# A change to a kernel

A Trainium2 kernel in raw Bass. Each change is traced through the code before it is run; then its result is given, and at the end why.

## The inputs

From the reference program:

~~~python
kernel_name = 'mk_decoder_preln_d1_seqx_r8_1b7959'
~~~

The reference program's inputs, by name, type and shape:

~~~text
x: float32 [128, 64, 128]
ctx_1024: float32 [128, 64, 128]
L0_attn_wq: float32 [128, 128]
L0_attn_bq: float32 [128]
L0_attn_wk: float32 [128, 128]
L0_attn_bk: float32 [128]
L0_attn_wv: float32 [128, 128]
L0_attn_bv: float32 [128]
L0_attn_wo: float32 [128, 128]
L0_attn_bo: float32 [128]
L0_xattn_Wq: float32 [128, 128]
L0_xattn_bq: float32 [128]
L0_xattn_Wk: float32 [128, 128]
L0_xattn_bk: float32 [128]
L0_xattn_Wv: float32 [128, 128]
L0_xattn_bv: float32 [128]
L0_xattn_Wo: float32 [128, 128]
L0_xattn_bo: float32 [128]
L0_ffn_norm_scale: float32 [128]
L0_ffn_w_router: float32 [8, 128]
L0_ffn_w_up: float32 [8, 512, 128]
L0_ffn_w_down: float32 [8, 128, 256]
~~~

## The kernel

This version passes the check below. Parts that the changes do not touch are left out, as marked.

~~~python
from contextlib import ExitStack
import math
import concourse.bass as bass
from concourse import mybir
F32, BF16 = mybir.dt.float32, mybir.dt.bfloat16
I32, U32 = mybir.dt.int32, mybir.dt.uint32
ALU = mybir.AluOpType
ACT = mybir.ActivationFunctionType
AX = mybir.AxisListType
P = 128
B, L, E, H = 128, 64, 128, 16
D = E // H
T = B * L
NT = T // P
GT = 4
NG = NT // GT
GW = GT * P
NE, HID, TOPK = 8, 256, 2
# ... lines 19 to 22 left out
XS = NXI // 2
# ... lines 24 to 29 left out
DEST, EXPERT, GATE, SLOPE, MEAN = E, E + 1, E + 3, E + 5, E + 6
# ... lines 31 to 48 left out
HALF = E // 2
def need(eng, sem, count):
    if not (isinstance(count, int) and count <= 0):
        eng.wait_ge(sem, count)
def bcast_rows(ap, rows, first, width):
    return bass.AP(ap.tensor, first, [[0, rows], [1, width]])
def build(nc, x, ctx_t, ctx_r, wqkv_p, b_all, wo, wq2, wk2, wv2t, wo2, bq2, bk2, bv2, scale, w_router, w_experts,
          tri, stri, ident, iota, dest, walk, place, late_in, out):
    with ExitStack() as ctx:
        def sb(name, shape, dt=F32):
            return ctx.enter_context(nc.sbuf_tensor(name, shape, dt))
# ... lines 60 to 67 left out
        wqkv = sb("wqkv", [P, 3 * E])
        wo_s, wq2_s, wk2_s, wv2t_s, wo2_s = (sb(n, [P, E]) for n in ("wo_s", "wq2_s", "wk2_s", "wv2t_s", "wo2_s"))
        bq2_s, bk2_s, bv2_s, scale_s = sb("bq2_s", [P, 1]), sb("bk2_s", [P, 1]), sb("bv2_s", [P, 1]), sb("scale_s", [P, 1])
        q_shift, wkk = sb("q_shift", [P, 3]), sb("wkk", [P, E + 1])
        wvo_s, bv2_wide = sb("wvo_s", [P, E]), sb("bv2_wide", [P, P])
        wr_s = sb("wr_s", [P, NE])
        w_s = sb("w_s", [P, NE * W_E])
# ... lines 75 to 81 stand in the diff
        tile2 = sb("tile2", [P, NT], BF16)
        walk_s = sb("walk_s", [P, (NTAB + 1) * NPAIR + 3])
        sums_of = walk_s[:, 0:NTAB * NPAIR].rearrange("p (m c) -> p m c", m=NTAB)
        pair_of = walk_s[:, NTAB * NPAIR:(NTAB + 1) * NPAIR]
# ... lines 86 to 91 left out
        ones3 = sb("ones3", [P, P], BF16)
# ... lines 93 to 95 left out
        vo_f, vo_r, vo_a, vo_b = (sb(f"vo_{n}", [3, E]) for n in ("f", "r", "a", "b"))
# ... lines 97 to 103 left out
        xh = sb("xh", [P, GT, E])
        xT = sb("xT", [P, GW])
        ex, rl = [sb(f"ex{i}", [P, 2 * E]) for i in range(2)], [sb(f"rl{i}", [P, 2 * E]) for i in range(2)]
        v8 = [sb(f"v8_{i}", [P, E]) for i in range(2)]
        qk = [sb(f"qk{i}", [P, GT, 2 * E]) for i in range(2)]
# ... lines 109 to 111 left out
        outer = [shared[:, i * D * E:(i + 1) * D * E] for i in range(GT)]
        R = sb("R", [P, (D + 1) * E])
        num = [sb(f"num{i}", [P, GT, E]) for i in range(2)]
        zq = sb("zq", [P, GT * E])
        den = sb("den", [P, GT * H])
        on = sb("on", [P, GT, E])
        oT = sb("oT", [P, GW])
# ... lines 119 to 123 left out
        x2T, k2T = sb("x2T", [P, GW]), sb("k2T", [P, GW])
        ct = [sb(f"ct{i}", [P, GW]) for i in range(2)]
# ... lines 126 to 195 left out
        silu = [[shared[:, LATE + k * HID:LATE + (k + 1) * HID] for k in (2 * i, 2 * i + 1)] for i in range(2)]
        hid = [[sb(f"hid{i}_{k}", [P, HID]) for k in range(2)] for i in range(2)]
        w_tile = [[ct[i][:], u[i][:].rearrange("p t e -> p (t e)")] for i in range(2)]
        eq, gt = [sb(f"eq{i}", [P, 2, TOPK]) for i in range(2)], [sb(f"gt{i}", [P, 2]) for i in range(4)]
# ... lines 200 to 209 stand in the diff
        bias_ch = sem("bias_ch")
        setup, padded = sem("setup"), sem("padded")
        x_in = sems("x_in", 2)
        ct_in = sems("ct_in", 2)
# ... lines 214 to 216 left out
        a_tr, a_xT, a_proj, a_pev, a_f, a_outer = (sem(n) for n in ("a_tr", "a_xT", "a_proj", "a_pev", "a_f", "a_outer"))
        b_run, b_mul, b_red = sem("b_run"), sem("b_mul"), sem("b_red")
        b_keys, b_dots = sem("b_keys"), sem("b_dots")
        c_den, c_rden, c_on, c_tr, c_oT, c_y, c_x1, c_st, c_mv, c_ve, c_rs = (
            sem(n) for n in ("c_den", "c_rden", "c_on", "c_tr", "c_oT", "c_y", "c_x1", "c_st", "c_mv", "c_ve", "c_rs"))
        d_xh, d_tr, d_xT, d_k, d_kT, d_gram, d_gd = (
            sem(n) for n in ("d_xh", "d_tr", "d_xT", "d_k", "d_kT", "d_gram", "d_gd"))
        w_mean, w_ch, kk_ch, kk_mm, kk_w = (sem(n) for n in ("w_mean", "w_ch", "kk_ch", "kk_mm", "kk_w"))
# ... lines 225 to 228 left out
        fold_wide, fold_mm, fold_w, fold_ch = (sem(n) for n in ("fold_wide", "fold_mm", "fold_w", "fold_ch"))
# ... lines 230 to 248 left out
        b_o2 = bias3[:, E:2 * E]
        b_vo = vo3[:].unsqueeze(1).broadcast_to([P, GT, E])
        def settle(eng):
            eng.sem_inc(settled, 1)
# ... lines 253 to 280 left out
        def expert_stage(n, i, shift):
            j, m = n + shift, NXI + n + shift
            if i is None:
                return (j, m - XS, m % NX, m // NX) if -XS <= j < NT else None
            return UNROLL * i + j, UNROLL * i + m - XS, m % NX, UNROLL // NX * i + m // NX
        def items_of(i, j):
            return (1,) if i is None and j == -XS else (0, 1)
        def new_pair(j):
            return [((2 * (j + XS) + h) % NX, (2 * (j + XS) + h) // NX) for h in range(2)]
        def expert_of(load, packs, n, i, shift, h):
            at = n if i is None else UNROLL * i + n
# ... lines 292 to 306 left out
        dyn = bass.ds
        block = ctx.enter_context(nc.Block())
        @block.sync
        def _(sp):
            def x_load(i):
                for k in range(2):
                    need(sp, x_in[k], i * 16)
                    sp.dma_start(X[:, bass.ds((2 * i + k) * GT, GT), :],
                                 x[:, bass.ds((2 * i + k) * GT, GT), :]).then_inc(x_in[k], 16)
            x_load(0)
            n_w = 0
            for dst, src in ((wqkv[:], wqkv_p), (id_s[:], ident), (b_wide, bcast_rows(b_all, P, 0, 3 * E)),
                             (bias_f, bcast_rows(b_all, 3, 3 * E, NBIAS))):
# ... lines 320 to 326 stand in the diff
                n_w += 16
            assert n_w == N_W
            with sp.Fori(1, NG // 2) as i:
                x_load(i)
            for k in range(2):
                sp.dma_start(ct[k][:], ctx_t[:, k * GW:(k + 1) * GW]).then_inc(ct_in[k], 16)
            def gram_store(g, p, r):
                sp.wait_ge(d_gd, g + 1)
                settle(sp)
                need(sp, gram_out[p], 16 * r)
                sp.dma_start(bass.AP(gram_d.tensor, g * (GT * P * 2 * L), [[2 * L, P], [P * 2 * L, GT], [1, 2 * L]]),
                             gd[p][:].rearrange("p t a b -> p t (a b)")).then_inc(gram_out[p], 16)
            def gram_and_context(i):
                for k in range(2):
                    g, p, r = grp(k, i)
                    gram_store(g, p, r)
                    sp.wait_ge(d_k, g + 1)
                    sp.dma_start(ct[p][:], ctx_t[:, bass.ds((g + 2) * GW, GW)]).then_inc(ct_in[p], 16)
            def diagonals(first, last):
# ... lines 346 to 348 left out
                sp.dma_start(diag[a:a + n], bass.AP(gram_d.tensor, a * L * 2 * L, [[L * 2 * L, n], [2 * L + 1, L], [1, L]])
# ... lines 350 to 356 left out
            def ctx_load(g, p, r):
                sp.dma_start(ct[p][:], ctx_r[:, dyn(g * GW, GW)]).then_inc(ct_in[p], 16)
            for g in (NG - 2, NG - 1):
                if g == NG - 1:
                    sp.wait_ge(d_k, NG)
                    for early in range(2):
                        ctx_load(*grp(early))
                sp.wait_ge(d_gd, g + 1)
                for h in range(2 if g < NG - 1 else 1):
                    first_b = (g - DIAG_PARTS[-1][1]) * 2 * GT + h
                    sp.dma_start(bass.AP(gram_t.tensor, first_b * PITCH, [[2 * L, L], [2 * PITCH, GT], [1, 2 * L]]),
# ... lines 368 to 408 left out
        def _(pool):
# ... lines 410 to 412 left out
            pool.memset(ones3[:], 1.0).then_inc(setup, 1)
# ... lines 414 to 429 left out
            def features(g, p, r, k):
# ... lines 431 to 435 left out
                nc.gpsimd.tensor_tensor(qk[p][:, k, :], ex[k % 2][:], rl[k % 2][:], ALU.add).then_inc(a_f, 1)
            def outer_product(g, p, r, k):
                t = GT * g + k
                pool.wait_ge(a_f, t + 1)
                pool.wait_ge(a_pev, 3 * t + 3)
# ... lines 441 to 443 left out
                nc.gpsimd.tensor_tensor(
                    outer[k].rearrange("p (h e d) -> p h e d", h=H, e=D), vv.unsqueeze(3).broadcast_to([P, H, D, D]),
                    kk.unsqueeze(2).broadcast_to([P, H, D, D]), ALU.mult).then_inc(a_outer, 1)
# ... lines 447 to 495 left out
            def gather(m):
# ... lines 497 to 503 left out
                nc.gpsimd.indirect_dma_start(xg[q], None, xs_d[:, :], bass.IndirectOffsetOnAxis(ap=rows, axis=0)
                                             ).then_inc(xg_in[q], 16)
            def write_rows(j):
                q = j % NX
                pool.wait_ge(x_y, XS + j + 1)
                settle(pool)
                nc.gpsimd.indirect_dma_start(
                    out[:, :], bass.IndirectOffsetOnAxis(ap=xg[(NXI + j) % NX][:, DEST:DEST + 1].bitcast(U32), axis=0),
                    yg[q], None).then_inc(yg_out[q], 16)
            pool.wait_ge(xs_out, 16 * NG)
            pool.wait_ge(r_idx, 1)
            settle(pool)
# ... lines 516 to 519 left out
            for j in range(NT):
                if j + AHEAD < NT:
                    gather(NXI + j + AHEAD)
                write_rows(j)
            for q in range(NX):
# ... lines 525 to 542 stand in the diff
                act.wait_ge(b_dots, 2 * g + 2)
                nc.scalar.activation(den[:], den[:], ACT.Copy, bias=ATT_EPS).then_inc(c_den, 1)
            def negative_mean(g, p, mv, mv_sem, mr, mr_sem):
                act.wait_ge(mv_sem, GT * g + GT)
                nc.scalar.activation(mr[:], mv[p][:, :, 0], ACT.Copy, scale=-1.0).then_inc(mr_sem, 1)
            def norm(g, p, rs, rs_sem, mr, mr_sem, nb, nb_sem, dst, dst_sem, own=GT):
                act.wait_ge(rs_sem, g + 1)
                act.wait_ge(mr_sem, g + 1)
                for k in range(own):
                    nc.scalar.activation(nb[p][:, k:k + 1], mr[:, k:k + 1], ACT.Copy, bias=1.0, scale=rs[p][:, k:k + 1]).then_inc(nb_sem, 1)
                for k in range(own):
                    act.wait_ge(nb_sem, GT * g + k + 1)
                    nc.scalar.activation(dst[:, k, :], X[:, bass.ds(GT * g + k, 1), :].rearrange("p a b -> p (a b)"),
                                         ACT.Identity, bias=nb[p][:, k:k + 1], scale=rs[p][:, k:k + 1]).then_inc(dst_sem, 1)
            def slot(n, i):
# ... lines 558 to 564 stand in the diff
                if a1:
                    a_evac_xT(*a1)
                if d:
                    negative_mean(d[0], d[1], mv_c, c_mv, mr_c, c_mr)
                if a1:
                    a_evac_proj(*a1, 0)
                if c:
                    act.wait_ge(c_tr, c[0] + 1)
                    need(act, c_y, c[0])
                    nc.scalar.activation(oT[:], bank[5][:], ACT.Copy).then_inc(c_oT, 1)
                if a1:
                    a_evac_proj(*a1, 1)
                if d:
                    g, p, r = d
                    need(act, d_tr, g)
                    norm(g, p, rs_c, c_rs, mr_c, c_mr, nb_c, c_nb, xh2, d_xh, GT // 2 if i is None and g == NG - 1 else GT)
# ... lines 581 to 587 stand in the diff
                    a_evac_proj(*a1, 2)
                if b:
                    denominators(*b)
                if a0:
                    g, p, r = a0
                    need(act, a_tr, g)
                    negative_mean(g, p, mv_a, a_mv, mr_a, a_mr)
                    norm(g, p, rs_a, a_rs, mr_a, a_mr, nb_a, a_nb, xh, a_xh)
                if a1:
                    a_evac_proj(*a1, 3)
                if d:
# ... lines 599 to 601 left out
                    nc.scalar.activation(gd[p][:], bank[6][:, 0:GT * L].rearrange("p (t l) -> p t l", t=GT)
                                         .unsqueeze(2).broadcast_to([P, GT, 2, L]), ACT.Copy, scale=1.0 / E).then_inc(d_gd, 1)
            slots(act, slot)
            act.wait_ge(d_gd, NG)
            first_b = (NG - 1 - DIAG_PARTS[-1][1]) * 2 * GT + 1
            act.dma_start(bass.AP(gram_t.tensor, first_b * PITCH, [[2 * L, L], [2 * PITCH, GT], [1, 2 * L]]),
                          gd[(NG - 1) % 2][L:2 * L].rearrange("p t a b -> p t (a b)")).then_inc(gram_out[(NG - 1) % 2], 16)
            def copy_u(g):
# ... lines 610 to 612 left out
                nc.scalar.activation(u_of(g).rearrange("p t e -> p (t e)") if g < PRE - 2 else
                                     u[g % 2][:].rearrange("p t e -> p (t e)"), bank[g % 2][:], ACT.Copy).then_inc(e_u, 1)
# ... lines 615 to 617 left out
            nc.scalar.activation(prob[:], scores[:], ACT.Exp, bias=neg_max[:, 0:1]).then_inc(prob_e, 1)
# ... lines 619 to 622 left out
            for g in range(2):
                src = bass.AP(prob_d.tensor, g * (GT * 2 * 2 * L) + (2 * L + 1), [[1, L], [2 * 2 * L, GT], [1, L]])
                act.dma_start(circ[g][L:2 * L, :, L:2 * L], src).then_inc(circ_in[g], 16)
            copy_u(PRE - 1)
            def cross_slot(n):
# ... lines 628 to 632 left out
                if f:
# ... lines 634 to 636 left out
                    nc.scalar.activation(xrT[:], bank[3][:], ACT.Copy).then_inc(f_xT, 1)
# ... lines 638 to 646 left out
            def rows_of(g):
                act.wait_ge(e_nb, g + 1)
                for t in range(GT * g, GT * g + GT):
                    nc.scalar.activation(xs[:, t, 0:E], X[:, t, :], ACT.Identity, bias=nb_e[:, t:t + 1],
                                         scale=rs_e[:, 0, t:t + 1]).then_inc(f_xr, 1)
            def clear(g):
# ... lines 653 to 655 left out
                nc.scalar.activation(X[:, GT * g:GT * g + GT, :].rearrange("p t e -> p (t e)"),
                                     zero[:, 0:1].broadcast_to([P, GW]), ACT.Copy).then_inc(cleared, 1)
            cross_slots(cross_slot)
            for b in range(NT // NSORT):
                act.wait_ge(o_tile, b + 1)
                need(act, o_mm, b - 1)
                nc.scalar.activation(is_row[b % 2][:, :, 0], is_tile[b % 2], ACT.Copy, scale=row_of).then_inc(o_part, 1)
            packs_act = [None, None]
            def expert_slot(n, i):
# ... lines 665 to 667 left out
                if xt:
# ... lines 669 to 673 left out
                    nc.scalar.activation(xgT[p][:, cols], bank[0][:, cols], ACT.Copy, scale=scale_s[:, 0:1]).then_inc(x_xT, 1)
                if xt and (i is not None or xt[0] >= 0):
                    j, t, q, r = xt
                    act.wait_ge(x_up, 2 * t - 2)
                    nc.scalar.activation(w_tile[n % 2][0], w_s[:, dyn(held[0] * W_E, 2 * HID)], ACT.Copy).then_inc(x_wa, 1)
                for h in range(2):
# ... lines 680 to 685 left out
                    if h == 0 and xt and (i is not None or xt[0] >= 0):
                        nc.scalar.activation(w_tile[n % 2][1][:, 0:HID], w_s[:, dyn(held[1] * W_E, HID)], ACT.Copy).then_inc(x_wa, 1)
                if own and (i is not None or own[0] >= 0):
# ... lines 689 to 691 left out
                    nc.scalar.activation(xl[p], xg[q][:, 0:E], ACT.Identity, scale=xg[q][:, SLOPE:SLOPE + 1],
                                         bias=xg[q][:, MEAN:MEAN + 1]).then_inc(x_xl, 1)
            expert_slots(act, expert_slot)
        @block.vector
        def _(dve):
            def fold_projection():
# ... lines 698 to 701 left out
                nc.vector.scalar_tensor_tensor(wqkv[:], b_wide, 1.0 / E, wqkv[:], ALU.mult, ALU.add).then_inc(w_ch, 1)
            def fold_queries():
                nc.vector.tensor_reduce(q_shift[:, 0:1], wq2_s[:], AX.X, ALU.add).then_inc(kk_ch, 1)
# ... lines 705 to 709 left out
                nc.vector.tensor_scalar(wq2_s[:], wq2_s[:], q_shift[:, 2:3], None, ALU.add).then_inc(kk_ch, 1)
            def split_biases():
                n = 0
                def step(ins):
                    nonlocal n
                    n += 1
                    ins.then_inc(bias_ch, 1)
                    dve.wait_ge(bias_ch, n)
                step(nc.vector.tensor_copy(bias_p[0][:], bias_f))
                step(nc.vector.tensor_tensor(bias_r, bias_f, bias_p[0][:], ALU.subtract))
                step(nc.vector.tensor_copy(bias_p[1][:], bias_r))
                step(nc.vector.tensor_tensor(bias_a, bias_r, bias_p[1][:], ALU.subtract))
                step(nc.vector.tensor_copy(bias_p[2][:], bias_a))
                step(nc.vector.tensor_scalar(bias_b, bias_p[0][:], id_s[0:3, 0:1], None, ALU.mult))
                step(nc.vector.scalar_tensor_tensor(bias_r, bias_p[1][:], id_s[0:3, 1:2], bias_b, ALU.mult, ALU.add))
                dve.wait_ge(padded, 2)
                step(nc.vector.scalar_tensor_tensor(bias3[0:3, :], bias_p[2][:], id_s[0:3, 2:3], bias_r, ALU.mult, ALU.add))
            def stats(g, p, st, st_sem, mv, mv_sem, seen, per_group):
                need(dve, mv_sem, GT * g)
                settle(dve)
                for k in range(GT):
                    nc.vector.bn_stats(st[:, k, :], X[:, bass.ds(GT * g + k, 1), :].rearrange("p a b -> p (a b)")
                                       ).then_inc(st_sem, 1)
            def moments(g, p, st, st_sem, mv, mv_sem, seen, per_group):
                dve.wait_ge(st_sem, GT * g + GT)
                need(dve, seen, per_group * (g - 1))
                settle(dve)
# ... lines 737 to 745 left out
            def times_q(g, p, r, k):
                t = GT * g + k
                need(dve, b_red, t)
                dve.wait_ge(b_run, t + 1)
# ... lines 750 to 756 stand in the diff
                dve.wait_ge(b_mul, t + 1)
                if k == 0:
                    need(dve, c_on, g - 1)
                nc.vector.tensor_reduce(num[p][:, k, :], R[:, 0:D * E].rearrange("p (x d) -> p x d", d=D), AX.X, ALU.add
                                        ).then_inc(b_red, 1)
# ... lines 762 to 769 stand in the diff
                nc.vector.tensor_reduce(den[:], zq[:].rearrange("p (x d) -> p x d", d=D), AX.X, ALU.add).then_inc(b_dots, 1)
            def split_fold():
                dve.wait_ge(fold_mm, 1)
                n = 0
                def step(ins):
                    nonlocal n
# ... lines 776 to 782 stand in the diff
                step(nc.vector.tensor_tensor(vo_a[:], vo_r[:], vo_p[1][:], ALU.subtract))
                step(nc.vector.tensor_copy(vo_p[2][:], vo_a[:]))
                step(nc.vector.tensor_scalar(vo_b[:], vo_p[0][:], id_s[0:3, 0:1], None, ALU.mult))
                step(nc.vector.scalar_tensor_tensor(vo_r[:], vo_p[1][:], id_s[0:3, 1:2], vo_b[:], ALU.mult, ALU.add))
# ... lines 787 to 793 stand in the diff
                need(dve, c_tr, g)
                dve.wait_ge(b_red, GT * g + GT)
                nc.vector.tensor_tensor(
                    on[:].rearrange("p t (h d) -> p (t h) d", h=H), num[p][:].rearrange("p t (h d) -> p (t h) d", h=H),
                    rden.unsqueeze(2).broadcast_to([P, GT * H, D]), ALU.mult).then_inc(c_on, 1)
            def add_attention(g, p, r):
                dve.wait_ge(c_y, g + 1)
                dve.wait_ge(a_xh, GT * g + GT)
                xg = X[:, bass.ds(GT * g, GT), :]
                nc.vector.tensor_tensor(xg, xg, bank[6][:].rearrange("p (t e) -> p t e", t=GT), ALU.add
                                        ).then_inc(c_x1, 1)
            def slot(n, i):
# ... lines 806 to 816 stand in the diff
                    dve.wait_ge(x_in[p], 16 * r + 16)
                    stats(g, p, st_a, a_st, mv_a, a_mv, a_nb, GT)
                if b:
                    sum_heads(*b, 1)
# ... lines 821 to 823 left out
                if i is None and n == FIRST:
                    fold_projection()
                    split_biases()
                if i is None and n == -1:
                    dve.wait_ge(w_in, N_W)
                    nc.vector.tensor_copy(bv2_wide[:], bv2_s[:, 0:1].broadcast_to([P, P])).then_inc(fold_wide, 1)
                    fold_queries()
                if i is None and n == NG:
                    split_fold()
                if b:
                    times_q(*b, 2)
                if c:
                    add_attention(*c)
                if b:
                    sum_heads(*b, 2)
                if c:
                    dve.wait_ge(c_x1, c[0] + 1)
                    stats(c[0], c[1], st_c, c_st, mv_c, c_mv, c_nb, GT)
                if b:
                    times_q(*b, 3)
# ... lines 844 to 850 stand in the diff
            nc.vector.tensor_copy(xs[:, :, DEST:DEST + 1].bitcast(U32), dest_s[:].unsqueeze(2)).then_inc(s_gate, 1)
            nc.vector.tensor_scalar(wr_s[:], wr_s[:], scale_s[:, 0:1], None, ALU.mult).then_inc(setup, 1)
            nc.vector.tensor_copy(stri_b[:], stri_s[:]).then_inc(setup, 1)
            nc.vector.tensor_scalar(select[:, 0:NT], iota_s[:, 0:NT], tile_of_row, row_weight, ALU.is_equal, ALU.mult).then_inc(setup, 1)
# ... lines 855 to 861 left out
            def last_rows(g, p):
                half = slice(GT // 2, GT)
# ... lines 864 to 873 left out
            last_rows(NG - 1, (NG - 1) % 2)
# ... lines 875 to 1077 left out
            dve.wait_ge(cleared, NG)
            packs_dve = [None, None]
            def expert_slot(n, i):
# ... lines 1081 to 1085 left out
                if down:
# ... lines 1087 to 1103 left out
                    else:
# ... lines 1105 to 1115 left out
                        if i is not None:
# ... lines 1117 to 1122 left out
                if up:
                    j, t, q, r = up
                    p, new = (n + 1) % 2, i is None and j < 0
                    dve.wait_ge(x_tr, t + 1)
                    for h in items_of(i, j):
                        if new:
                            row, item = xg[new_pair(j)[h][0]], item_x[:, 2 * (j + XS) + h:2 * (j + XS) + h + 1]
                        else:
                            row, item = xg[q], item_r[:, dyn(j, 1), h]
                        nc.vector.scalar_tensor_tensor(eq[p][:, h, :], row[:, EXPERT:EXPERT + TOPK], item,
                                                       row[:, GATE:GATE + TOPK], ALU.is_equal, ALU.mult
                                                       ).then_inc(x_eq, 2 // len(items_of(i, j)))
                    dve.wait_ge(x_eq, 2 * t + 2)
                    own = slice(items_of(i, j)[0], 2)
# ... lines 1137 to 1145 left out
        def _(pe):
            def mm(o, l, r, start=True, stop=True):
                return nc.tensor.matmul(o, l, r, start=start, stop=stop, skip_group_check=True)
            def transposes(o, src):
# ... lines 1150 to 1193 stand in the diff
            def slot(n, i):
# ... lines 1195 to 1238 stand in the diff
                    need(pe, d_gd, g - 1)
                    if i is None and g == 0:
                        pe.wait_ge(bias_ch, 8)
                    mm(bank[6][:], ones3[:], b_o, True, False)
                    for k in range(GT):
                        last = mm(bank[6][:, k * P:(k + 1) * P], oT[:, k * P:(k + 1) * P], wo_s[:], False, k == GT - 1)
# ... lines 1245 to 1247 left out
                if d:
                    g, p, r = d
                    if i is None and g == NG - 1:
# ... lines 1251 to 1253 left out
                    if i is None and g == NG - 1:
# ... lines 1255 to 1259 left out
                if i is None and n == -1:
# ... lines 1261 to 1263 left out
                if d:
                    g = d[0]
                    pe.wait_ge(d_xT, g + 1)
                    pe.wait_ge(d_kT, g + 1)
                    if i is not None:
                        pe.wait_ge(c_x1, g + 2)
                    else:
                        pe.wait_ge(c_x1, min(g + 2, NG))
                    for k in range(GT):
                        for h in range(2):
                            cols = slice(k * P + h * L, k * P + h * L + L)
                            last = mm(bank[6][h * L:h * L + L, k * L:(k + 1) * L], k2T[:, cols], x2T[:, cols])
# ... lines 1276 to 1278 left out
            mm(bank[1][:, 0:3 * E], ones_f[:], wqkv[:]).then_inc(w_mean, 1)
            slots(pe, slot)
            def v_product(g, p, r):
                pe.wait_ge(ct_in[p], 16 * (NG // 2 + 1) + 16 * r)
# ... lines 1283 to 1287 left out
            pe.wait_ge(b_mul, NT)
            pe.wait_ge(fold_w, 1)
            pe.wait_ge(fold_ch, 9)
# ... lines 1291 to 1296 left out
            mm(bank[4][:, 0:L], ones_f[:], mean_late[:], False, True).then_inc(mean_mm, 1)
            mm(bank[3][:, 0:L], late_of, mean_late[:]).then_inc(mean_mm, 1)
# ... lines 1299 to 1353 left out
            mm(bank[0][:, 0:NPAIR], ones_f[0:NPAIR, :], wide_f[0:NPAIR, 0:NPAIR]).then_inc(r_mm, 1)
            pe.wait_ge(r_ch, TILE_READY)
            mm(bank[2][:, 0:NXI], ones_f[0:NPAIR, :], wide_f[0:NPAIR, NPAIR:2 * NPAIR]).then_inc(r_mm, 1)
# ... lines 1357 to 1367 left out
            mm(bank[3][:, 0:NT + NXI], row_t, select[:]).then_inc(r_mm, 1)
            pe.wait_ge(r_ch, BEGUN_READY)
            mm(bank[4][:, 0:5 * NT], ones_f[0:NPAIR, :], begun[0:NPAIR].rearrange("p m j -> p (m j)")).then_inc(r_mm, 1)
            keep_warm(5, 4)
            pe.wait_ge(r_ch, MASK_READY)
            nc.tensor.transpose(bank[6][:, 0:P], new_mask[:], id_s[:]).then_inc(r_mm, 1)
# ... lines 1374 to 1437 left out
    for last, now in zip(walk, walk[1:]):
# ... lines 1439 to 1444 left out
PAIR_AT, HELD, FRESH = pair_walk()
# ... lines 1446 to 1456 left out
_NAMES = ("x", "ctx_t", "ctx_r", "wqkv_p", "b_all", "wo", "wq2", "wk2", "wv2t", "wo2", "bq2", "bk2", "bv2", "scale",
          "w_router", "w_experts", "tri", "stri", "ident", "iota", "dest", "walk", "place", "late_in")
def _arrays(**v):
    import numpy as np
    f = np.ascontiguousarray
    a = {k: np.asarray(w) for k, w in v.items()}
    s, t = np.arange(P)[:, None], np.arange(P)[None, :]
    iota = np.zeros((P, 162), np.float32)
    iota[:, :159] = np.arange(159)
    iota[:, 159] = np.arange(P)
    iota[:, 160] = np.arange(P) % NT
    iota[:, 161] = np.where(np.arange(P) < NT, 1, P)
    p, c = np.arange(P)[:, None], np.arange(NPAIR)[None, :]
    before = np.zeros((NPAIR + 1, NPAIR))
# ... lines 1471 to 1474 left out
    walk, place = np.zeros((P, NTAB + 1, NPAIR)), np.zeros((P, 2 * NT + NXI))
    steps = np.zeros((P, 3))
    for k, pair in enumerate(PAIR_AT):
        last = [before[ends(k - 1, h)] if k else 0 for h in range(2)]
        walk[k] = [before[k], before[ends(k, 0)] - last[0], before[ends(k, 1)] - last[1],
                   before[ends(k, FRESH[k])] if k else before[0], np.arange(NPAIR) == pair]
        step = [a - b for a, b in zip(HELD[k], HELD[k - 1] if k else [0, 0])]
        steps[k] = [step[0], step[1], step[0] + NE * step[1]]
    place[:, 0:NT] = P * np.arange(NT)
    place[:, NT:2 * NT] = P * np.arange(NT) + p
    place[:, 2 * NT:] = np.array(NEW_EXPERT) + 1
    return {
        "dest": (p * NT + np.arange(NT)[None, :]).astype(np.uint32),
        "walk": np.concatenate([walk.reshape(P, -1), steps], axis=1).astype(np.float32),
        "place": place.astype(np.float32),
# ... lines 1490 to 1497 stand in the diff
        "wo2": a["L0_xattn_Wo"], "bq2": a["L0_xattn_bq"].reshape(P, 1), "bk2": a["L0_xattn_bk"].reshape(P, 1),
        "scale": a["L0_ffn_norm_scale"].reshape(P, 1), "w_router": f(a["L0_ffn_w_router"].T),
# ... lines 1500 to 1506 stand in the diff
        "late_in": (t == EARLY_B + s // OCT).astype(np.float32),
    }
def kernel(**inputs):
    import numpy as _np
# ... lines 1511 to 1522 left out
~~~

## The check

Each version is built for the chip and then run in the instruction-level simulator with its race detector on. The run must end, and the outputs must be finite and agree with the reference within bounds. A version can fail by a data race, a semaphore race, a deadlock, NaN or inf, wrong values, a read of memory that it has not written, or a refusal by the build. The simulator fills memory that was never written with NaN and refuses most reads of bytes that still belong to an earlier tile. The race detector takes semaphore waits and drains, with what follows from them, as order. Queue order serves between TensorE's matmuls and transposes, except in the row-tile case below; on another engine it does not order a compute instruction's write after an earlier compute instruction's read, whatever the distance. It also counts as data races, when nothing orders them, two engines on one PSUM bank and 32-partition quadrant, reads included; two matmuls from different row tiles of one tiling mode into one bank and quadrant; and two Pool instructions in which different Q7 cores both read or both write the same 16 partitions, the cores being counted from each operand's start partition. A wait on an engine's compute instruction covers its earlier compute instructions. Most reads of SBUF or PSUM bytes last written under another tensor's name are refused, padding included.

## Change 1, to the kernel above

~~~diff
--- before.py
+++ after.py
@@ -75,7 +75,8 @@
         diag = w_s[:, 0:L * L].rearrange("p (t l) -> p t l", t=L)
         late = w_s[:, L * L:L * L + L // OCT * L].rearrange("p (t l) -> p t l", t=L // OCT)
         late_of = w_s[:, L * L + L // OCT * L:L * L + L // OCT * L + P]
-        tri_s, stri_s, id_s = sb("tri_s", [P, P]), sb("stri_s", [P, P]), sb("id_s", [P, P])
+        tris_s, stri_s, id_s = sb("tris_s", [P, 2 * P]), sb("stri_s", [P, P]), sb("id_s", [P, P])
+        tri_s, tri_f = tris_s[:, 0:P], tris_s[:, P:2 * P]
         iota_s = sb("iota_s", [P, 162])
         row_of, tile_of_row, row_weight = (iota_s[:, 159 + j:160 + j] for j in range(3))
         iota2 = sb("iota2", [P, P, 2], BF16)
@@ -200,10 +201,10 @@
         y0 = sb("y0", [P, E])
         def psum(name, banks=1):
             return ctx.enter_context(nc.psum_tensor(name, [P, banks * 512], F32))
-        bank = [psum("bank0"), psum("bank1")]
-        run = psum("run", 2)
-        bank += [run[:, i * 512:(i + 1) * 512] for i in range(2)] + [psum(f"bank{i}") for i in range(4, 8)]
-        rden = bank[4][:, 0:GT * H]
+        run = [psum("run0", 2), psum("run1", 2)]
+        bank = [run[0][:, 0:512], psum("bank1"), run[1][:, 0:512], run[1][:, 512:1024], psum("bank4"), psum("bank5"),
+                psum("bank6"), run[0][:, 512:1024]]
+        rden = bank[6][:, 0:GT * H]
         settled = sem("settled")
         const_in = sem("const_in")
         w_in = sem("w_in")
@@ -320,7 +321,7 @@
                 sp.dma_start(dst, src).then_inc(const_in, 16)
             for dst, src in ((wo_s[:], wo), (wq2_s[:], wq2), (wk2_s[:], wk2), (wv2t_s[:], wv2t),
                              (wo2_s[:], wo2), (bq2_s[:], bq2), (bk2_s[:], bk2), (bv2_s[:], bv2), (scale_s[:], scale),
-                             (wr_s[:], w_router), (tri_s[:], tri), (stri_s[:], stri),
+                             (wr_s[:], w_router), (tris_s[:], tri), (stri_s[:], stri),
                              (iota_s[:], iota), (dest_s[:], dest), (walk_s[:], walk), (place_s[:], place),
                              (late_of, late_in)):
                 sp.dma_start(dst, src).then_inc(w_in, 16)
@@ -525,18 +526,19 @@
                 pool.wait_ge(yg_out[q], 16 * NT // NX)
         @block.scalar
         def _(act):
+            v_halves = bass.AP(bank[1][:].tensor, 0, [[512, P], [HALF + 2 * E, 2], [1, HALF]])
             def a_evac_xT(g, p, r):
                 act.wait_ge(a_tr, g + 1)
                 need(act, a_proj, GT * g)
-                nc.scalar.activation(xT[:], bank[0][:], ACT.Copy).then_inc(a_xT, 1)
+                nc.scalar.activation(xT[:], bank[5][:], ACT.Copy).then_inc(a_xT, 1)
             def a_evac_proj(g, p, r, k):
                 t = GT * g + k
                 act.wait_ge(a_proj, t + 1)
                 need(act, a_f, t - 1)
-                nc.scalar.activation(ex[k % 2][:], bank[1][:, 0:2 * E], ACT.Relu, scale=-1.0).then_inc(a_pev, 1)
-                nc.scalar.activation(rl[k % 2][:], bank[1][:, 0:2 * E], ACT.Relu).then_inc(a_pev, 1)
+                nc.scalar.activation(ex[k % 2][:], bank[1][:, HALF:HALF + 2 * E], ACT.Relu, scale=-1.0).then_inc(a_pev, 1)
+                nc.scalar.activation(rl[k % 2][:], bank[1][:, HALF:HALF + 2 * E], ACT.Relu).then_inc(a_pev, 1)
                 need(act, a_outer, t - 1)
-                nc.scalar.activation(v8[k % 2][:], bank[1][:, 2 * E:3 * E], ACT.Copy).then_inc(a_pev, 1)
+                nc.scalar.activation(v8[k % 2][:].rearrange("p (c x) -> p c x", c=2), v_halves, ACT.Copy).then_inc(a_pev, 1)
                 act.wait_ge(a_pev, 3 * t + 1)
                 nc.scalar.activation(ex[k % 2][:], ex[k % 2][:], ACT.Exp, scale=-1.0).then_inc(a_ex, 1)
             def denominators(g, p, r):
@@ -558,7 +560,7 @@
                 a0, a1, b, c, d = (stage(n, i, s) for s in (2, 1, 0, -1, -2))
                 if i is None and n == 1:
                     act.wait_ge(kk_mm, 1)
-                    nc.scalar.activation(wkk[:], bank[7][:, 0:E + 1], ACT.Copy).then_inc(kk_w, 1)
+                    nc.scalar.activation(wkk[:], bank[6][:, 0:E + 1], ACT.Copy).then_inc(kk_w, 1)
                 if i is None and n == NG:
                     act.wait_ge(fold_mm, 1)
                     nc.scalar.activation(wvo_s[:], bank[1][:, 0:E], ACT.Copy).then_inc(fold_w, 1)
@@ -581,7 +583,7 @@
                 if d:
                     act.wait_ge(d_k, d[0] + 1)
                     need(act, d_gram, d[0])
-                    nc.scalar.activation(k2T[:], bank[7][:], ACT.Identity, bias=wkk[:, E:E + 1]).then_inc(d_kT, 1)
+                    nc.scalar.activation(k2T[:], bank[4][:], ACT.Identity, bias=wkk[:, E:E + 1]).then_inc(d_kT, 1)
                     act.wait_ge(d_tr, d[0] + 1)
                     nc.scalar.activation(x2T[:], bank[5][:], ACT.Copy).then_inc(d_xT, 1)
                 if a1:
@@ -750,7 +752,7 @@
                 qq = qk[p][:, k, 0:E].rearrange("p (h d) -> p h d", h=H)
                 nc.vector.tensor_tensor(
                     R[:, 0:D * E].rearrange("p (h e d) -> p h e d", h=H, e=D),
-                    run[:].rearrange("p (h e d) -> p h e d", h=H, e=D),
+                    run[k % 2][:].rearrange("p (h e d) -> p h e d", h=H, e=D),
                     qq.unsqueeze(2).broadcast_to([P, H, D, D]), ALU.mult).then_inc(b_mul, 1)
             def sum_heads(g, p, r, k):
                 t = GT * g + k
@@ -762,8 +764,8 @@
             def key_dots(g, p, r):
                 dve.wait_ge(b_keys, g + 1)
                 nc.vector.tensor_tensor(
-                    zq[:].rearrange("p (k b x) -> p b k x", k=GT, b=2), bank[4][:].rearrange("p (b k x) -> p b k x", b=2, k=GT),
-                    qk[p][:, :, 0:E].rearrange("p k (b x) -> p b k x", b=2), ALU.mult).then_inc(b_dots, 1)
+                    zq[:].rearrange("p (k c x) -> p c k x", k=GT, c=2), bank[4][:].rearrange("p (c k x) -> p c k x", c=2, k=GT),
+                    qk[p][:, :, 0:E].rearrange("p k (c x) -> p c k x", c=2), ALU.mult).then_inc(b_dots, 1)
             def sum_dots(g, p, r):
                 dve.wait_ge(b_dots, 2 * g + 1)
                 need(dve, c_rden, g)
@@ -776,7 +778,7 @@
                     n += 1
                     ins.then_inc(fold_ch, 1)
                     dve.wait_ge(fold_ch, n)
-                step(nc.vector.tensor_copy(vo_f[:], bank[0][0:3, 0:E]))
+                step(nc.vector.tensor_copy(vo_f[:], bank[4][0:3, 0:E]))
                 step(nc.vector.tensor_copy(vo_p[0][:], vo_f[:]))
                 step(nc.vector.tensor_tensor(vo_r[:], vo_f[:], vo_p[0][:], ALU.subtract))
                 step(nc.vector.tensor_copy(vo_p[1][:], vo_r[:]))
@@ -787,7 +789,8 @@
                 step(nc.vector.scalar_tensor_tensor(vo3[0:3, :], vo_p[2][:], id_s[0:3, 2:3], vo_r[:], ALU.mult, ALU.add))
             def inverses(g, p, r):
                 dve.wait_ge(c_den, g + 1)
-                need(dve, c_on, g)
+                need(dve, d_gd, g - 1)
+                need(dve, c_x1, g)
                 nc.vector.reciprocal(rden, den[:]).then_inc(c_rden, 1)
             def quotients(g, p, r):
                 dve.wait_ge(c_rden, g + 1)
@@ -806,11 +809,16 @@
                 a0, a1, b, c = (stage(n, i, s) for s in (2, 1, 0, -1))
                 if b:
                     times_q(*b, 0)
+                    sum_heads(*b, 0)
+                if c:
+                    if i is None and c[0] == 0:
+                        dve.wait_ge(kk_w, 1)
+                    inverses(*c)
+                if b:
+                    times_q(*b, 1)
                 if c:
                     quotients(*c)
                 if b:
-                    sum_heads(*b, 0)
-                    times_q(*b, 1)
                     key_dots(*b)
                 if a0:
                     g, p, r = a0
@@ -844,7 +852,6 @@
                 if c:
                     moments(c[0], c[1], st_c, c_st, mv_c, c_mv, c_nb, GT)
                 if b:
-                    inverses(*b)
                     sum_heads(*b, 3)
             slots(dve, slot)
             dve.wait_ge(w_in, N_W)
@@ -1150,44 +1157,32 @@
                 for k in range(GT):
                     last = nc.tensor.transpose(o[:, k * P:(k + 1) * P], src[:, k, :], id_s[:])
                 return last
-            def turn_quotients():
-                settle(pe)
-                for k in range(GT):
-                    for b in range(2):
-                        for c in range(2):
-                            own = slice(c * HALF, c * HALF + HALF)
-                            last = mm(bank[5][own, k * P + b * HALF:k * P + b * HALF + HALF],
-                                      on[own, k, b * HALF:b * HALF + HALF], id_s[own, own])
-                return last
+            def backwards(k):
+                return bass.AP(xT[:].tensor, k * P + P - 1, [[GW, P], [-1, P]])
             def running_sums(g, p, r, k):
                 t = GT * g + k
                 pe.wait_ge(a_outer, t + 1)
-                need(pe, b_mul, t)
+                need(pe, b_mul, t - 1)
                 settle(pe)
-                for b in range(2):
-                    for c in range(2):
-                        own = slice(b * L, b * L + L)
-                        last = mm(run[c * L:c * L + L, b * 512:b * 512 + 512], tri_s[own, own], outer[k][own, c * 512:c * 512 + 512])
+                for c in range(2):
+                    for row in range(2):
+                        own, to = slice(row * L, row * L + L), (row + c) % 2 * L
+                        last = mm(run[k % 2][to:to + L, c * 512:c * 512 + 512], (tri_s, tri_f)[c][own, to:to + L],
+                                  outer[k][own, c * 512:c * 512 + 512])
                 last.then_inc(b_run, 1)
             def key_sums(g, p, r):
                 pe.wait_ge(a_f, GT * g + GT)
-                need(pe, c_on, g)
-                for b in range(2):
-                    for c in range(2):
-                        last = mm(bank[4][c * L:c * L + L, b * GT * HALF:(b + 1) * GT * HALF], tri_s[:, b * L:b * L + L],
-                                  qk[p][:, :, E + c * HALF:E + c * HALF + HALF])
-                last.then_inc(b_keys, 1)
+                need(pe, b_dots, 2 * g - 1)
+                need(pe, d_kT, g - 2)
+                mm(bank[4][:, 0:GT * HALF], tri_s[:], qk[p][:, :, E:E + HALF])
+                mm(bank[4][:, GT * HALF:2 * GT * HALF], tri_f[:], qk[p][:, :, E + HALF:2 * E]).then_inc(b_keys, 1)
             def project(g, p, r, k):
                 t = GT * g + k
                 if k == 0:
                     pe.wait_ge(a_xT, g + 1)
                 need(pe, a_pev, 3 * t)
-                mm(bank[1][:, E:3 * E], xT[:, k * P:(k + 1) * P], wqkv[:, E:3 * E])
-                for b in range(2):
-                    for c in range(2):
-                        last = mm(bank[1][c * L:c * L + L, b * HALF:b * HALF + HALF], xT[:, k * P + b * L:k * P + b * L + L],
-                                  wqkv[:, c * HALF:c * HALF + HALF])
-                last.then_inc(a_proj, 1)
+                mm(bank[1][:, 0:2 * E], xT[:, k * P:(k + 1) * P], wqkv[:, 0:2 * E])
+                mm(bank[1][:, 2 * E:3 * E], backwards(k), wqkv[:, 2 * E:3 * E]).then_inc(a_proj, 1)
             def keep_warm(of, times):
                 for _ in range(times):
                     mm(bank[of][:], ones3[:], ones3[:].unsqueeze(1).broadcast_to([P, 512 // P, P]))
@@ -1195,44 +1190,55 @@
                 a1, b, c, d = (stage(n, i, s) for s in (1, 0, -1, -2))
                 if i is None and n == 0:
                     pe.wait_ge(kk_ch, 4)
-                    mm(bank[7][:, 0:E], wk2_s[:], wq2_s[:])
-                    mm(bank[7][:, E:E + 1], wq2_s[:], bk2_s[:]).then_inc(kk_mm, 1)
+                    mm(bank[6][:, 0:E], wk2_s[:], wq2_s[:])
+                    mm(bank[6][:, E:E + 1], wq2_s[:], bk2_s[:]).then_inc(kk_mm, 1)
                 if i is None and n == NG:
                     pe.wait_ge(a_pev, 3 * NT)
                     pe.wait_ge(fold_wide, 1)
                     mm(bank[1][:, 0:E], wv2t_s[:], wo2_s[:])
-                    mm(bank[0][:, 0:E], ones3[:], b_o2, True, False)
-                    mm(bank[0][:, 0:E], bv2_wide[:], wo2_s[:], False, True).then_inc(fold_mm, 1)
+                    pe.wait_ge(b_dots, 2 * NG - 1)
+                    mm(bank[4][:, 0:E], ones3[:], b_o2, True, False)
+                    mm(bank[4][:, 0:E], bv2_wide[:], wo2_s[:], False, True).then_inc(fold_mm, 1)
                 if a1:
                     pe.wait_ge(a_xh, GT * a1[0] + GT)
                     need(pe, a_xT, a1[0])
-                    transposes(bank[0], xh).then_inc(a_tr, 1)
+                    need(pe, d_xT, a1[0] - 3)
+                    transposes(bank[5], xh).then_inc(a_tr, 1)
                 if b:
                     running_sums(*b, 1)
-                    key_sums(*b)
                 if a1:
                     if i is None and a1[0] == 0:
                         pe.wait_ge(w_ch, 2)
                     project(*a1, 0)
-                if d:
-                    g, p, r = d
-                    pe.wait_ge(ct_in[p], 16 * r + 16)
-                    need(pe, d_kT, g)
-                    if i is None and g == 0:
-                        pe.wait_ge(kk_w, 1)
-                    mm(bank[7][:], wkk[:, 0:E], ct[p][:]).then_inc(d_k, 1)
+                if b:
+                    key_sums(*b)
                 if a1:
                     project(*a1, 1)
                 if i is None and n == NG:
                     pe.wait_ge(b_mul, NT)
                     keep_warm(2, 10)
                 if c:
+                    if a1:
+                        pe.wait_ge(a_xT, a1[0] + 1)
                     pe.wait_ge(c_on, c[0] + 1)
-                    turn_quotients().then_inc(c_tr, 1)
+                    transposes(bank[5], on).then_inc(c_tr, 1)
                 if i is None and n == NG:
                     keep_warm(2, 2)
                 if b:
                     running_sums(*b, 2)
+                if d:
+                    g, p, r = d
+                    pe.wait_ge(ct_in[p], 16 * r + 16)
+                    need(pe, d_kT, g)
+                    if i is None:
+                        need(pe, b_dots, 2 * min(g + 2, NG - 1) + 1)
+                    else:
+                        pe.wait_ge(b_dots, 2 * (g + 2) + 1)
+                    if i is None and g == 0:
+                        pe.wait_ge(kk_w, 1)
+                    if i is None and n == NG:
+                        pe.wait_ge(fold_ch, 1)
+                    mm(bank[4][:], wkk[:, 0:E], ct[p][:]).then_inc(d_k, 1)
                 if c:
                     g = c[0]
                     pe.wait_ge(c_oT, g + 1)
@@ -1490,8 +1496,8 @@
         "x": f(a["x"].reshape(NT, P, E).transpose(1, 0, 2)),
         "ctx_t": f(a["ctx_1024"].reshape(T, E).T),
         "ctx_r": f(a["ctx_1024"][:, ::-1].reshape(T, E).T),
-        "wqkv_p": np.concatenate([a["L0_attn_wq"], a["L0_attn_wk"], a["L0_attn_wv"]], axis=1),
-        "b_all": np.concatenate([a["L0_attn_bq"], a["L0_attn_bk"], a["L0_attn_bv"], a["L0_attn_bo"],
+        "wqkv_p": np.concatenate([a["L0_attn_wv"][:, :HALF], a["L0_attn_wq"], a["L0_attn_wk"], a["L0_attn_wv"][:, HALF:]], axis=1),
+        "b_all": np.concatenate([a["L0_attn_bv"][:HALF], a["L0_attn_bq"], a["L0_attn_bk"], a["L0_attn_bv"][HALF:], a["L0_attn_bo"],
                                  a["L0_xattn_bo"]]),
         "bv2": a["L0_xattn_bv"].reshape(P, 1),
         "wo": a["L0_attn_wo"], "wq2": f(a["L0_xattn_Wq"].T), "wk2": f(a["L0_xattn_Wk"].T), "wv2t": f(a["L0_xattn_Wv"].T),
@@ -1500,7 +1506,7 @@
         "w_experts": np.concatenate([
             a["L0_ffn_w_up"].transpose(2, 0, 1).reshape(E, NE, 2 * HID),
             a["L0_ffn_w_down"].reshape(NE, E, 2, P).transpose(3, 0, 2, 1).reshape(P, NE, 2 * E)], axis=2).reshape(P, NE * W_E),
-        "tri": ((s <= t) & (s // L == t // L)).astype(np.float32),
+        "tri": np.concatenate([(r <= t) & (r // L == t // L) for r in (s, P - 1 - s)], axis=1).astype(np.float32),
         "stri": (s < t).astype(np.float32),
         "ident": np.eye(P, dtype=np.float32),
         "iota": iota,
~~~

### Trace

1. Hunks in order.
- `tris_s` [P, 256] replaces `tri_s`; `tri_s`, `tri_f` are views of it.
- PSUM: `run` becomes two two-bank tensors. run0 = bank[0]+bank[7], run1 = bank[2]+bank[3]. `rden` moves from bank 4 to bank 6.
- The DMA of `tri` fills 256 columns.
- ACT: xT evacuates bank 5; q/k read columns 64:320 of bank 1; v reads two halves through `v_halves`.
- `wkk` comes from bank 6; `k2T` from bank 4.
- DVE: `times_q` reads `run[k % 2]`; `key_dots` is relabelled; `split_fold` reads bank 4; `inverses` gets new waits and moves to the next slot.
- PE: new `running_sums`, `key_sums`, `project`; `turn_quotients` becomes plain transposes; `d_k` moves later, into bank 4; the fold uses bank 4.
- Host: `wqkv_p`, `b_all`, `tri` are permuted or widened.

2. PSUM size: run0 2, run1 2, bank1, 4, 5 and 6 make 8 banks, which is exactly the total. The list order gives bank[7] = `run[0][:, 512:1024]`, as later indices expect.

3. Values of the projection. Columns of `wqkv` are v0 0:64, q 64:192, k 192:320, v1 320:384. The first matmul (0:256) uses tokens in order; the second (256:384) uses `backwards(k)`, so k's upper half and v1 stand at partition s for token 127-s. q is all in order. `v_halves` starts at 0 and steps 64+256 = 320, so columns 0:64 and 320:384. `HALF:HALF + 2 * E` is 64:320, q then k. `b_all` has the same permutation over 3E, so the column-wise fold in `scalar_tensor_tensor(wqkv[:], b_wide, ...)` agrees.

4. Legality of `backwards`: start k*128+127, step -1, count 128 stays inside its GW-wide row, and dim 0 steps one row. The Trainium skill allows negative column steps for the fast weight load of non-fp32 weights; for this fp32 operand it gives no rule forbidding one, and later dims are plain element steps. The address range is in bounds. A builder refusal cannot be read off any printed line; this remains a residual risk.

5. Running sums. H=16, D=8, so `outer` has 1024 columns and each half is 8 heads. c=0: rows 0:64 go to partitions 0:64 and 64:128 to 64:128 with `tri_s`. c=1: row 0 goes to 64:128, row 1 to 0:64. `tri_f[s,t]` is (127-s <= t) in one block of 64; s in 0..63 gives tokens 64..127, matching `to` = 64. Partition t then holds the prefix sum of token t, and q at partition t is the same token. Values agree.

6. Do two row tiles meet in one bank and quadrant? In bank half 0, row tile 0 writes quadrants 0-1 and row tile 1 writes 2-3; in half 1 the reverse. For every t the pairing is the same, so each quadrant of each bank only ever sees one row tile. `keep_warm(2, ...)` uses full rows, a different tiling mode, after `pe.wait_ge(b_mul, NT)`. No conflict.

7. Double buffer: `need(pe, b_mul, t - 1)`. Tile t reuses the buffer of t-2, whose read makes b_mul t-1. At t=0 and 1 the need is void; at t=4 it is 3, covering tile 2. GT=4 keeps k%2 equal to t%2. `R` is still single, and `need(dve, b_red, t)` guards it.

8. `key_sums`: full-K matmuls, 256 columns each. `bank[4]` is (c k x), `zq` is written as (k c x), and q is viewed as (c x); the result is per token and head. Bank 4 reuse: `b_dots >= 2g-1` is key_dots of g-1; `d_kT >= g-2` covers group g-3, the `d_k` of the previous slot. `d_k` for d=n-2 waits b_dots 2(d+2)+1 = 2n+1, key_dots of this slot. With n=NG, min gives 2(NG-1)+1 = 2NG-1, reachable.

9. Bank 4 at n=NG: the fold matmuls wait b_dots 2NG-1; the `d_k` of slot NG-1 was evacuated before gram's `pe.wait_ge(d_kT, g + 1)`. `d_k` then waits `fold_ch` 1, the `vo_f` copy, the only read of bank 4 in split_fold. DVE reaches split_fold after inverses and quotients of NG-1, neither of which needs `d_k`. No cycle.

10. Bank 5, three users per slot. a_tr (n+1) waits `a_xT` and `d_xT >= a1-3` = n-2, group n-3, last slot's transposes; last slot's oT was covered by `pe.wait_ge(c_oT, g + 1)` before c_y. Then `transposes(bank[5], on)` waits `a_xT >= a1+1`. Without a1, the previous user is d_tr, covered by PE's `d_xT` wait for gram. The d_tr lines are left out, but sit after the printed c_oT wait. Each evacuation is awaited.

11. Bank 6: `inverses` for g=n-1 needs `d_gd >= g-1` (gram of g-2 = n-3, last slot's) and `c_x1 >= g`. The quotients read of `rden` ends at c_on, and c_y needs c_oT, which follows c_tr, which waits c_on. Gram waits `c_x1`. At slot 1 the `wkk` read is closed by `dve.wait_ge(kk_w, 1)`; ACT does that first in slot 1, with kk_mm from slot 0. Is bank 6 otherwise touched between? Only kk_mm in slot 0, before any rden.

12. Moved `inverses`: c_den for n-1 is made by ACT in slot n-1 (`denominators(*b)`). `sum_dots` needs `c_rden >= g`, now satisfied by inverses earlier in the same DVE slot if `sum_dots` lies in the omitted lines after `sum_heads(*b, 1)`. Since it waits on b_dots 2g+1 from key_dots, it cannot usefully precede that, and inverses precedes key_dots.

13. Cycle search in a middle slot. PE: a_tr, sums 1, project 0, key_sums, project 1, c_on, transposes, sums 2, d_k. ACT: xT, proj 0, c_tr, proj 1, d_k. DVE: times_q 0, sum_heads 0, inverses, times_q 1, quotients, key_dots. project 1 needs proj 0's a_pev, before ACT's c_tr wait. Quotients need sums 1 at most, issued before PE's c_on wait. key_dots needs b_keys, also before it. d_k needs key_dots. Inverses' d_gd comes from ACT's previous slot, whose gram needs c_x1 of n-2, done in DVE's previous slot. All resolve.

14. After the loop: bank 0 is now run0; PE waited b_mul NT in slot NG, so v_product writes after the last reads. Bank 4's `mean_mm` follows gram's d_kT wait. `on` is in plain token order, so oT equals the former layout. SBUF grows 512 bytes; the total cannot be formed.

15. Weighing: values, bank reuse and waits all close. The riskiest new access is `d_k` sharing bank 4 with key sums, closed by `pe.wait_ge(b_dots, 2 * (g + 2) + 1)` and `need(pe, d_kT, g - 2)`; the negative step is the remaining doubt. The forecast is a pass.

Verdict before the run: it passes the check (chance of passing: 80 in 100).

### Result

The version was refused by the build.

~~~text
AssertionError: matmul: the stationary operand (lhsT) lowers to [[512, 128], [-1, 128]], whose free dimension has a negative step; the compiler back end reads the stationary operand back to front, so lhsT cannot be reversed (the compiler back end: "RHS AP cannot have negative stride")
  line 261, in slots: slot(n, None)
  line 1212, in slot: project(*a1, 0)
  line 1185, in project: mm(bank[1][:, 2 * E:3 * E], backwards(k), wqkv[:, 2 * E:3 * E]).then_inc(a_proj, 1)
  line 1155, in mm: return nc.tensor.matmul(o, l, r, start=start, stop=stop, skip_group_check=True)
~~~

## Trying a fix

Step 4 named this risk and left it open. In the message, `[512, 128]` is the partition dim, where 512 is `GW`, and `[-1, 128]` is the free dim that `backwards(k)` gives the stationary operand of the second matmul in `project`. A stationary operand may not be reversed. The upper column half only needs its two 64-token blocks exchanged, not a mirror. Two matmuls with forward 64-column slices of `xT`, each written to the other 64 partitions of `bank[1]`, supply that, as the earlier `project` wrote `c * L:c * L + L`. Partition s then holds token (s + 64) % 128, so the host's second `tri` block, which assumes 127 - s, has to follow. `running_sums`, `key_sums` and `v_halves` can stay: they rely only on the blocks being exchanged and on `tri_f` naming the token of each row. No other printed operand uses `backwards`.

~~~diff
--- before.py
+++ after.py
@@ -1158,6 +1158,4 @@
                     last = nc.tensor.transpose(o[:, k * P:(k + 1) * P], src[:, k, :], id_s[:])
                 return last
-            def backwards(k):
-                return bass.AP(xT[:].tensor, k * P + P - 1, [[GW, P], [-1, P]])
             def running_sums(g, p, r, k):
                 t = GT * g + k
@@ -1183,5 +1181,8 @@
                 need(pe, a_pev, 3 * t)
                 mm(bank[1][:, 0:2 * E], xT[:, k * P:(k + 1) * P], wqkv[:, 0:2 * E])
-                mm(bank[1][:, 2 * E:3 * E], backwards(k), wqkv[:, 2 * E:3 * E]).then_inc(a_proj, 1)
+                for row in range(2):
+                    first = k * P + (1 - row) * L
+                    last = mm(bank[1][row * L:row * L + L, 2 * E:3 * E], xT[:, first:first + L], wqkv[:, 2 * E:3 * E])
+                last.then_inc(a_proj, 1)
             def keep_warm(of, times):
                 for _ in range(times):
@@ -1507,5 +1508,5 @@
             a["L0_ffn_w_up"].transpose(2, 0, 1).reshape(E, NE, 2 * HID),
             a["L0_ffn_w_down"].reshape(NE, E, 2, P).transpose(3, 0, 2, 1).reshape(P, NE, 2 * E)], axis=2).reshape(P, NE * W_E),
-        "tri": np.concatenate([(r <= t) & (r // L == t // L) for r in (s, P - 1 - s)], axis=1).astype(np.float32),
+        "tri": np.concatenate([(r <= t) & (r // L == t // L) for r in (s, (s + L) % P)], axis=1).astype(np.float32),
         "stri": (s < t).astype(np.float32),
         "ident": np.eye(P, dtype=np.float32),
~~~

Every stationary slice now steps forward, and the exchanged blocks match `tri_f`: rows 0:64 hold tokens 64 to 127 and feed partitions 64:128. The new matmuls use all 128 rows and differ only in their column tile, so no row tiles meet in `bank[1]`. `a_proj` still rises once per tile, on the last matmul. The build stopped at the first projection, so a later fault in the moved waits, or in left-out lines, could still show. The retraced waits close, so a pass is likely. Chance of passing: 77 in 100.

The patched version passed the check.

The run confirms that forward 64-column slices are accepted and that the block-swapped `tri` gives values within bounds; the patched version was not run on a chip. The patch cures the fault and adds no wait. It gives up the two-matmul projection: `project` now issues three per tile, against five before the change. A reversed copy of `xT`, written at the evacuation of bank 5, might have served too, at the price of SBUF; it was not tried.

## Why change 1 failed

The rule that decides the case comes from the message: the builder refuses a stationary operand whose free dimension steps backwards. The Trainium skill's TensorE page gives a range of column steps, negative ones included, as a condition of the fast weight load, which only non-fp32 weights can use, so that range gave no cover to this fp32 operand. Before the change, `project` passed ascending slices of `xT` and chose the output partitions by column tile, so nothing was reversed.

On a chip. The build refuses this version, so no program exists and nothing reaches a chip.

The trace in hindsight. Step 4 stopped at the right line and found the address range in bounds, then left the refusal as "a residual risk", and step 15 still forecast a pass. An in-bounds pattern with one row per partition step was taken as likely legal for a stationary operand. The column-step range for the fast weight load could not settle that, as step 4 itself saw that it concerns non-fp32 weights.

The printed code showed what was new: a step of -1 in the second argument of `mm`, beside ascending slices in the other stationary operands printed around it. That made it the least supported access in the change, yet step 15 ranked the shared bank 4 as riskiest and the negative step after it.

The bank reuse and waits traced in steps 7 to 11 were left as they were by the patch, and the patched version passed with them.

To carry over. When a change gives a matmul's stationary operand a new access pattern, hand-built or sliced, check the sign of its free-dimension step: the builder refuses a negative one. Swapping ascending blocks and matching the masks to the new order avoids the reversal.
